# A change to a kernel

A Trainium2 kernel in raw Bass. Each change is traced through the code before it is run; then its result is given, and at the end why.

## The inputs

From the reference program:

~~~python
kernel_name = 'mk_decoder_postln_d1_seqx_r8_5469e0'
~~~

The reference program's inputs, by name, type and shape:

~~~text
x: float32 [16, 64, 512]
ctx_4096: float32 [16, 64, 512]
L0_attn_Wq: float32 [512, 512]
L0_attn_Wk: float32 [512, 128]
L0_attn_Wv: float32 [512, 128]
L0_attn_Wo: float32 [512, 512]
L0_xattn_Wq: float32 [512, 64]
L0_xattn_Wkv: float32 [1024, 64]
L0_xattn_Wout: float32 [64, 512]
L0_xattn_b_out: float32 [64]
L0_xattn_g: float32 [1, 64, 1]
L0_ffn_gate_w: float32 [16, 512]
L0_ffn_bias: float32 [16]
L0_ffn_Wg: float32 [16, 256, 512]
L0_ffn_Wu: float32 [16, 256, 512]
L0_ffn_Wd: float32 [16, 512, 256]
L0_ffn_Sg: float32 [256, 512]
L0_ffn_Su: float32 [256, 512]
L0_ffn_Sd: float32 [512, 256]
~~~

## The kernel

This version passes the check below. Parts that the changes do not touch are left out, as marked.

~~~python
from contextlib import ExitStack
import concourse.bass as bass
import concourse.mybir as mybir
import numpy as np
F32, F16, BF16, U32 = mybir.dt.float32, mybir.dt.float16, mybir.dt.bfloat16, mybir.dt.uint32
ALU = mybir.AluOpType
ACT = mybir.ActivationFunctionType
AX = mybir.AxisListType
B, S, H = 16, 64, 512
PAIRS = B // 2
HC = H // 128
NHQ, NHKV, D = 32, 8, 16
REP = NHQ // NHKV
NKV = NHKV * D
XH, XD = 8, 64
E, TOPK, I = 16, 4, 256
EPS = 1e-5
WS = 64.0
NEG = -1e30
LANES, SUBS = 96, 2
# ... lines 21 to 28 left out
def due(count):
    return not isinstance(count, int) or count > 0
def decoder_layer(nc, d):
    ctx = ExitStack()
    with ctx:
        def sb(name, shape, dt=F32):
            return ctx.enter_context(nc.sbuf_tensor(name, shape, dt))
        pairs_stack = ExitStack()
        def sb_pairs(name, shape, dt=F32):
            return pairs_stack.enter_context(nc.sbuf_tensor(name, shape, dt))
        def sem(name):
            return ctx.enter_context(nc.semaphore(name))
        ident = sb("ident", [128, 128])
# ... lines 42 to 45 left out
        xf_l = sb("xf_l", [128, PAIRS, HC, 128], F16)
        score = sb("score", [128, PAIRS, E])
# ... lines 48 to 54 stand in the diff
        wqkv_h = sb_pairs("wqkv_h", [128, HC, 768], F16)
        wqkv_l = sb_pairs("wqkv_l", [128, HC, 768], F16)
        wo = sb_pairs("wo", [128, REP, H])
# ... lines 58 to 72 left out
        x_st = sb_pairs("x_st", [128, H])
# ... lines 74 to 76 left out
        qk_cos = sb_pairs("qk_cos", [128, NHQ + NHKV, 2, 8])
# ... lines 78 to 88 stand in the diff
        st1 = sb_pairs("st1", [128, 6])
# ... lines 90 to 99 left out
        k_e = sb_pairs("k_e", [128, 2, H])
# ... lines 101 to 104 left out
        qsum = sb_pairs("qsum", [128, 8, XH])
# ... lines 106 to 113 stand in the diff
        oc = sb_pairs("oc", [128, H])
# ... lines 115 to 121 left out
        x2_st = sb_pairs("x2_st", [128, H])
# ... lines 123 to 142 stand in the diff
        s_kx, s_kxs, s_m, s_krec, s_mts = (sem(n) for n in ("s_kx", "s_kxs", "s_m", "s_krec", "s_mts"))
        s_qmm, s_qmax, s_qsub, s_qexp, s_qsum, s_qrec = (sem(n) for n in ("s_qmm", "s_qmax", "s_qsub", "s_qexp", "s_qsum", "s_qrec"))
        s_qnorm, s_qtr, s_xq = (sem(n) for n in ("s_qnorm", "s_qtr", "s_xq"))
        s_fin, s_oc, s_osq, s_var, s_vln, s_rst = (sem(n) for n in ("s_fin", "s_oc", "s_osq", "s_var", "s_vln", "s_rst"))
        s_ln2, s_rs2, s_x2st, s_x2t, s_xfh, s_xfl, s_gate, s_score = (
            sem(n) for n in ("s_ln2", "s_rs2", "s_x2st", "s_x2t", "s_xfh", "s_xfl", "s_gate", "s_score"))
        s_y2 = sem("s_y2")
        s_zero, s_ldsh, s_x2w = sem("s_zero"), sem("s_ldsh"), sem("s_x2w")
        s_out = [sem(f"s_out{i}") for i in range(4)]
# ... lines 152 to 158 stand in the diff
            iteration(1, True, True, True)
# ... lines 160 to 166 left out
        def q_runs(j, u, lag, keys, prev):
            return keys if u - 2 - lag >= 0 else prev
        def k_tile(j, u):
            return (j, u - 1) if u >= 1 else (j - 1, 7)
# ... lines 171 to 177 stand in the diff
            @block.sync
            def _(sp):
# ... lines 180 to 183 left out
                def load_x(j):
                    if due(4 * j - 3):
                        sp.wait_ge(s_ln1, 4 * j - 3)
                    sp.dma_start(x_st[:], d["x"][bass.ds(j, 1)].rearrange("o p h -> (o p) h")).then_inc(s_ld_x, 16)
# ... lines 188 to 232 left out
            def _(pe):
                def qkv(j):
                    pe.wait_ge(s_xh, j + 1)
                    pe.wait_ge(s_xl, j + 1)
                    if due(j):
                        pe.wait_ge(s_ot, j)
                    if due(4 * j - 3):
                        pe.wait_ge(s_ln1, 4 * j - 3)
                    parts = [(xt_h, wqkv_h), (xt_h, wqkv_l), (xt_l, wqkv_h)]
                    for lo, n in ((0, 512), (512, 256)):
                        for i, (x, w) in enumerate(parts):
                            for c in range(HC):
                                mm = pe.matmul(pa[:, lo:lo + n], x[:, c, :], w[:, c, lo:lo + n],
                                               start=(i == 0 and c == 0), stop=(i == 2 and c == HC - 1))
                    mm.then_inc(s_qkv, 1)
# ... lines 248 to 298 stand in the diff
                    pe.wait_ge(s_wraw, 16 * len(RAW))
                    for h in range(XH):
                        for b in range(2):
                            mm = pe.matmul(pf[64 * b:64 * b + 64, 64 * h:64 * h + 64], wv_in[:, h, :], wout_in[:, h, :],
                                           start=True, stop=True)
                    mm.then_inc(s_setp, 1)
                def attention(j):
                    pe.wait_ge(s_wl, 2)
                    qkv(j)
                    setup()
# ... lines 309 to 318 stand in the diff
                    pe.wait_ge(s_seta, SETA)
                def k_product(j, u):
# ... lines 321 to 324 left out
                        pe.wait_ge(s_kexp, 8 * j + u)
# ... lines 326 to 337 stand in the diff
                    pe.wait_ge(s_ld_ct, 16 * (j + 1))
# ... lines 339 to 352 left out
                def q_product(j, u):
# ... lines 354 to 357 left out
                        pe.wait_ge(s_qsub, 8 * j + u)
# ... lines 359 to 370 stand in the diff
                    pe.wait_ge(s_xq, 8 * j + 8)
                    for t in range(4):
                        for b in range(2):
                            mm = pe.matmul(pf[64 * b:64 * b + 64, :], m_t[:, t, b, :], x_q[:, b, t, :],
                                           start=(t == 0), stop=(t == 3))
                    mm.then_inc(s_fin, 1)
                def variance(j):
                    pe.wait_ge(s_osq, j + 1)
                    pe.matmul(pf[:], onesbd[:], osq[:], start=True, stop=True).then_inc(s_var, 1)
# ... lines 380 to 394 left out
                def iteration(j, attend, keys, prev):
                    for u in range(8):
# ... lines 397 to 409 stand in the diff
                            if u == 0:
# ... lines 411 to 434 stand in the diff
                                turn_x2(j - 1)
                            if u == 7:
                                gate(j - 1)
                        if attend and u == 7:
# ... lines 439 to 441 left out
            def _(act):
                def split_x(j):
# ... lines 444 to 446 left out
                    act.activation(xt_h[:], xt_st[:], ACT.Copy).then_inc(s_xh, 1)
                def values(j):
                    act.wait_ge(s_rope, 4 * j + 3)
                    if due(j):
                        act.wait_ge(s_pv, j)
                    for b in range(2):
                        for g in range(2):
                            act.activation(vbd[64 * g:64 * g + 64, b, :, g, :],
                                           pa[64 * b:64 * b + 64, 640:768].rearrange("p (a g d) -> p a g d", a=4, g=2)[:, :, g, :],
# ... lines 456 to 483 stand in the diff
                    act.wait_ge(s_rs1, 2 * j + 1)
                    act.activation(rstd1[:], ln1[:], ACT.Exp, scale=-0.5).then_inc(s_rs1, 1)
                def split_c(j, b):
# ... lines 487 to 489 left out
                    act.activation(cs[64 * b:64 * b + 64, b, :], ctx_st[64 * b:64 * b + 64, :], ACT.Copy).then_inc(s_ch, 1)
                def split_x1(j, b):
                    act.wait_ge(s_ln1, 4 * j + 4)
# ... lines 493 to 507 left out
                def k_out(j, u):
                    b, dt = u // 4, u % 4
                    act.wait_ge(s_ktr, 8 * j + u + 1)
                    if u == 0:
# ... lines 512 to 518 stand in the diff
                        act.wait_ge(s_m, j)
                    act.activation(kx[:], pf[:], ACT.Copy).then_inc(s_kxs, 1)
                def q_exp(j, u):
                    act.wait_ge(s_qsub, 8 * j + u + 1)
                    act.activation(q_e[:, u % 2, :], q_e[:, u % 2, :], ACT.Exp, scale=1 / WS).then_inc(s_qexp, 1)
                def q_tout(j, u):
                    b, nt = u // 4, u % 4
                    act.wait_ge(s_qtr, 8 * j + u + 1)
                    if u == 0:
# ... lines 528 to 534 stand in the diff
                        act.wait_ge(s_ln2, 4 * j - 3)
                    act.activation(oc[:], pf[:], ACT.Identity, bias=bc[:]).then_inc(s_oc, 1)
                    act.wait_ge(s_oc, j + 1)
                    act.activation(osq[:], oc[:], ACT.Square).then_inc(s_osq, 1)
                def root_o(j):
                    act.wait_ge(s_var, j + 1)
                    act.activation(ort[:], pf[:], ACT.Ln, bias=eps[:]).then_inc(s_vln, 1)
                    act.wait_ge(s_vln, j + 1)
                    act.activation(ort[:], ort[:], ACT.Exp, scale=-0.5).then_inc(s_rst, 1)
                def root2(j):
                    act.wait_ge(s_ln2, 4 * j + 3)
                    act.activation(ln2[:], mv2[:, 1:2], ACT.Ln, bias=eps[:]).then_inc(s_rs2, 1)
# ... lines 547 to 551 left out
                def score_out(j):
                    act.wait_ge(s_gate, j + 1)
                    act.activation(score[:, bass.ds(j, 1), :].rearrange("p o e -> p (o e)"), pf[:, 0:E], ACT.Copy,
                                   scale=-1 / WS).then_inc(s_score, 1)
                def setup():
                    act.wait_ge(s_wraw, 16 * len(RAW))
                    act.activation(xwq_h[:], xw_in[:, 0, :], ACT.Copy, scale=WS).then_inc(s_seta, 1)
                    act.activation(xwk_h[:], xw_in[:, 1, :], ACT.Copy, scale=-1.0).then_inc(s_seta, 1)
                    act.activation(gw_h[:], gw_in[:], ACT.Copy, scale=WS).then_inc(s_seta, 1)
                def attention(j):
                    split_x(j)
                    setup()
# ... lines 564 to 574 stand in the diff
                    split_x1(j, 0)
                    split_x1(j, 1)
                    act.wait_ge(s_setv, SETV)
                def iteration(j, attend, keys, prev):
                    for u in range(8):
                        qj, qu = q_tile(j, u, 0)
# ... lines 581 to 588 stand in the diff
                            k_out(*k_tile(j, u))
                        if prev:
# ... lines 591 to 613 left out
                        if attend:
                            if u == 1:
# ... lines 616 to 630 stand in the diff
                    act.activation(wqkv_h[:, c:c + 2, :], w_in[:, c:c + 2, :], ACT.Copy, scale=WS).then_inc(s_wh, 1)
                walk(act, attention, iteration)
            @block.vector
            def _(dve):
                def rotate(j):
                    dve.wait_ge(s_qkv, j + 1)
                    if due(j):
                        dve.wait_ge(s_qkt, j)
                    qk = pa[:, 0:H + NKV].rearrange("p (a b c) -> p a b c", b=2, c=8)
                    n = NHQ + NHKV
                    dve.tensor_tensor(qk_cos[:].rearrange("p a b c -> p a (b c)"), qk.rearrange("p a b c -> p a (b c)"),
                                      rope[:, 0, :].unsqueeze(1).to_broadcast([128, n, 16]), ALU.mult).then_inc(s_rope, 1)
                    for half in range(2):
                        dve.tensor_tensor(qk_sin[:, :, half, :], qk[:, :, 1 - half, :],
                                          rope[:, 1, 8 * half:8 * half + 8].unsqueeze(1).to_broadcast([128, n, 8]),
                                          ALU.mult).then_inc(s_rope, 1)
                    dve.wait_ge(s_rope, 4 * j + 3)
# ... lines 648 to 678 stand in the diff
                    dve.memset(pause[:], 0.0)
                    dve.bn_aggr(mv1[:], st1[:]).then_inc(s_ln1, 1)
                def norm1(j):
                    dve.wait_ge(s_rs1, 2 * j + 2)
                    dve.tensor_scalar(xres[:, bass.ds(j, 1), :].rearrange("p o h -> p (o h)"), y1[:], mv1[:, 0:1], rstd1[:],
                                      ALU.subtract, ALU.mult).then_inc(s_ln1, 1)
                def k_max(j, u):
# ... lines 686 to 688 left out
                    dve.tensor_reduce(kmx[:, u:u + 1], pk[:, 0:512], AX.X, ALU.min).then_inc(s_kmax, 1)
# ... lines 690 to 740 left out
                def setup():
                    dve.wait_ge(s_const, 16 * len(CONSTS))
                    dve.tensor_copy(mask_q[:], mask_q_in).then_inc(s_setv, 1)
                    dve.tensor_copy(mask_k[:], mask_k_in).then_inc(s_setv, 1)
                    dve.wait_ge(s_wraw, 16 * len(RAW))
                    dve.tensor_reduce(bmean[:], xvec[:, 2:2 + XD], AX.X, ALU.add).then_inc(s_setv, 1)
                    dve.wait_ge(s_seta, SETA)
                    for raw, hi, lo in ((xw_in[:, 0, :], xwq_h[:], xwq_l[:]), (gw_in[:], gw_h[:], gw_l[:])):
                        dve.scalar_tensor_tensor(lo, raw, WS, hi, ALU.mult, ALU.subtract).then_inc(s_setv, 1)
                    dve.scalar_tensor_tensor(xwk_l[:], xw_in[:, 1, :], -1.0, xwk_h[:], ALU.mult, ALU.subtract).then_inc(s_setv, 1)
                def setup_values():
# ... lines 752 to 760 stand in the diff
                                          pmean[rows, :].unsqueeze(2).to_broadcast([64, XH, XD]), ALU.subtract).then_inc(s_setv, 1)
                def attention(j):
                    setup()
                    rotate(j)
# ... lines 765 to 774 stand in the diff
                    for u in range(8):
                        qj, qu = q_tile(j, u, 0)
                        tj, tu = q_tile(j, u, 1)
                        if u == 0 and prev:
# ... lines 779 to 796 left out
                        if attend:
                            if u == 1:
                                rotate(j + 1)
# ... lines 800 to 817 stand in the diff
                                             ALU.mult, ALU.subtract).then_inc(s_wl, 1)
# ... lines 819 to 828 stand in the diff
                    pool.tensor_tensor(q, q, qrec[:, u, :].unsqueeze(2).to_broadcast([128, XH, XD]),
                                       ALU.mult).then_inc(s_qnorm, 1)
# ... lines 831 to 840 left out
                def split_c(j, b):
# ... lines 842 to 844 left out
                    pool.tensor_tensor(cs[64 - 64 * b:128 - 64 * b, b, :], ctx_st[64 * b:64 * b + 64, :],
                                       cs[64 * b:64 * b + 64, b, :], ALU.subtract).then_inc(s_cl, 1)
                def split_x1(j, b):
# ... lines 848 to 850 left out
                    pool.tensor_tensor(xs[64 - 64 * b:128 - 64 * b, b, :],
                                       xres[64 * b:64 * b + 64, bass.ds(j, 1), :].rearrange("p o h -> p (o h)"),
# ... lines 853 to 861 stand in the diff
                    pool.wait_ge(s_cl, 2 * j + 2)
# ... lines 863 to 866 left out
                def iteration(j, attend, keys, prev):
                    for u in range(8):
                        tj, tu = q_tile(j, u, 1)
# ... lines 870 to 881 left out
                        if keys and prev:
# ... lines 883 to 886 left out
                                split_c(j, 1)
# ... lines 888 to 895 stand in the diff
                                split_c(j + 1, 0)
                        if prev and u == 7:
# ... lines 898 to 903 stand in the diff
        z = sb("z", [128, 2, I])
# ... lines 905 to 921 left out
        ones = sb("ones", [128, 128], F16)
        sel = sb("sel", [128, PAIRS, E], F16)
        mask = sb("mask", [128, PAIRS, TOPK, E])
        top = sb("top", [128, PAIRS, 8])
# ... lines 926 to 945 left out
        earlier = sb("earlier", [128, E, E])
# ... lines 947 to 974 left out
        PIECES = [(0, GUC // 2), (GUC // 2, GUC)]
# ... lines 976 to 982 left out
        with nc.Block() as block:
# ... lines 984 to 1034 left out
            def _(pe):
                def shared(tiles):
                    first, behind = tiles[0], tiles[-1] + 1
# ... lines 1038 to 1146 left out
            def _(act):
# ... lines 1148 to 1152 left out
                def shared(tiles):
                    first, behind = tiles[0], tiles[-1] + 1
# ... lines 1155 to 1170 left out
                def split_gu(s, piece):
                    lo, hi = PIECES[piece]
# ... lines 1173 to 1252 left out
            def _(dve):
# ... lines 1254 to 1358 left out
                def split_gu(s, piece):
                    lo, hi = PIECES[piece]
                    dve.scalar_tensor_tensor(w_l[:, s, lo:hi], gu_raw[:, s, lo:hi], WS, w_h[:, s, lo:hi],
                                             ALU.mult, ALU.subtract).then_inc(s_gul, 1)
                def split_x(h, sub):
                    hi = xg_h[:, h, :, LANES * sub:LANES * sub + LANES]
# ... lines 1365 to 1457 left out
def layouts(i):
# ... lines 1459 to 1462 left out
    wo = i["L0_attn_Wo"].reshape(NHKV, REP, D, H).transpose(1, 0, 2, 3).reshape(REP, 128, H)
# ... lines 1464 to 1468 left out
    ang = (np.arange(S, dtype=np.float32)[:, None] * inv[None, :]).astype(np.float32)
    cos, sin = np.cos(ang) / np.float32(WS), np.sin(ang) / np.float32(WS)
    rope = np.stack([np.concatenate([cos, cos], 1), np.concatenate([-sin, sin], 1)], 1)
    q = np.arange(S)
# ... lines 1473 to 1478 stand in the diff
    gu, down = gu.reshape(E + 1, 128, -1), down.reshape(E + 1, 128, -1)
    return {
        "wgu": c(gu[1:].reshape(E * 128, -1)), "wdn": c(down[1:].reshape(E * 128, -1)), "wsh": c(np.concatenate([gu[0], down[0]], 1)),
        "tri": np.triu(np.ones((128, 128), np.float16), 1),
# ... lines 1483 to 1488 left out
        "xw": c(np.stack([dup(i["L0_xattn_Wq"].T), dup(xwkv[:H].T)], 1)),
        "wv": c(xwkv[H:].reshape(XH, XD, XD).transpose(1, 0, 2)),
        "wout": c(i["L0_xattn_Wout"].T.reshape(XH, XD, XD).transpose(1, 0, 2)),
        "xvec": c(np.concatenate([dup(b[:, None]), dup(g[:, None]), np.broadcast_to(b, (128, XD))], 1)),
# ... lines 1493 to 1499 stand in the diff
def kernel(**inputs):
    import concourse.bacc as bacc
    from concourse.bass_utils import run_bass_kernel_spmd
    arrays = {f"{n}_dram": a for n, a in layouts({n: np.asarray(a) for n, a in inputs.items()}).items()}
# ... lines 1504 to 1509 left out
~~~

## The check

Each version is built for the chip and then run in the instruction-level simulator with its race detector on. The run must end, and the outputs must be finite and agree with the reference within bounds. A version can fail by a data race, a semaphore race, a deadlock, NaN or inf, wrong values, a read of memory that it has not written, or a refusal by the build. The simulator fills memory that was never written with NaN and refuses most reads of bytes that still belong to an earlier tile.

## Change 1, to the kernel above

~~~diff
--- before.py
+++ after.py
@@ -48,7 +48,11 @@
         sh_raw_t = sb("sh_raw", [128, WEXP])
         before = sb("before", [128, E, E])
         rope = sb_pairs("rope", [128, 2, 16])
-        kmask = sb_pairs("kmask", [128, NHKV])
+        kmask = sb_pairs("kmask", [128, 2])
+        ones_gd = sb_pairs("ones_gd", [128, 2 * D])
+        identb = sb_pairs("identb", [128, 128], BF16)
+        pick_g = sb_pairs("pick_g", [128, 4, 128], BF16)
+        bias_t = sb_pairs("bias_t", [128, 512], BF16)
         mask_q = sb_pairs("mask_q", [128, 128], BF16)
         mask_k = sb_pairs("mask_k", [128, NHKV, S], BF16)
         onesbd = sb_pairs("onesbd", [128, 128])
@@ -78,11 +82,10 @@
         qk_sin = sb_pairs("qk_sin", [128, NHQ + NHKV, 2, 8])
         vbd = sb_pairs("vbd", [128, 2, 4, 2, D])
         q_t = sb_pairs("q_t", [128, 2, REP, S])
-        kbd = sb_pairs("kbd", [128, 2, NHKV, S])
-        prob = sb_pairs("prob", [128, 2, 16, S])
-        amax = sb_pairs("amax", [128, 2, 16])
-        asum = sb_pairs("asum", [128, 2, 16])
-        arec = sb_pairs("arec", [128, 2, 16])
+        kbd = sb_pairs("kbd", [128, 2, 2, S])
+        amax = sb_pairs("amax", [128, 2, 4, 4])
+        shift = sb_pairs("shift", [128, 2, 128, 2], BF16)
+        arec = sb_pairs("arec", [128, 512])
         prob_t = sb_pairs("prob_t", [128, 2, 4, 256])
         o_t = sb_pairs("o_t", [128, REP, 2, S])
         y1 = sb_pairs("y1", [128, H])
@@ -106,8 +109,9 @@
         qrec = sb_pairs("qrec", [128, 8, XH])
         q_e = sb_pairs("q_e", [128, 2, H])
         x_q = sb_pairs("x_q", [128, 2, 4, H])
-        mask_q_in = prob[:].rearrange("p b g m -> p (b g m)")[:, 0:128]
-        mask_k_in = prob[:, 1, 0:NHKV, :]
+        staged = prob_t[:].rearrange("p b g c -> p (b g c)")
+        mask_q_in, mask_k_in = staged[:, 0:128], staged[:, 128:640].rearrange("p (g m) -> p g m", m=S)
+        pick_in, bias_in = staged[:, 640:1152].rearrange("p (g m) -> p g m", m=128), staged[:, 1152:1664]
         zero = sb_pairs("zero", [128, H])
         w_in = k_t[:].rearrange("p b t c -> p (b t c)")[:, 0:HC * 768].rearrange("p (c n) -> p c n", c=HC)
         xw_in = x_q[:].rearrange("p b t c -> p (b t c)")[:, 0:2 * H].rearrange("p (c n) -> p c n", c=2)
@@ -123,20 +127,18 @@
         sh_raw = sh_raw_t[:]
         x2_rows = nc.dram_tensor("x2_rows", (B * S, H), F32, kind="Internal").ap()
         y_rows = nc.dram_tensor("y_rows", (TILES * LANES, H), F32, kind="Internal").ap()
-        pa = ctx.enter_context(nc.psum_tensor("pa", [128, 1536], F32))
-        pf = ctx.enter_context(nc.psum_tensor("pf", [128, 512], F32))
-        pk = ctx.enter_context(nc.psum_tensor("pk", [128, 1024], F32))
-        px = ctx.enter_context(nc.psum_tensor("px", [128, 1024], F32))
-        pgu = pk[:].rearrange("p (i c) -> p i c", i=2)
-        py = px[:].rearrange("p (i c) -> p i c", i=2)
-        pzt = pf[:, 0:256]
+        pa = pairs_stack.enter_context(nc.psum_tensor("pa", [128, 2048], F32))
+        pf = pairs_stack.enter_context(nc.psum_tensor("pf", [128, 512], F32))
+        pk = pairs_stack.enter_context(nc.psum_tensor("pk", [128, 512], F32))
+        px = pairs_stack.enter_context(nc.psum_tensor("px", [128, 512], F32))
+        pt = pairs_stack.enter_context(nc.psum_tensor("pt", [128, 512], F32))
         s_const, s_wraw, s_wqkv, s_wh, s_wl = (sem(n) for n in ("s_const", "s_wraw", "s_wqkv", "s_wh", "s_wl"))
-        s_setv, s_setp, s_seta = sem("s_setv"), sem("s_setp"), sem("s_seta")
+        s_setv, s_setp, s_seta, s_setg = sem("s_setv"), sem("s_setp"), sem("s_seta"), sem("s_setg")
         s_ld_xt, s_ld_x, s_ld_c, s_ld_ct = (sem(n) for n in ("s_ld_xt", "s_ld_x", "s_ld_c", "s_ld_ct"))
         s_xh, s_xl, s_qkv, s_rope, s_vbd = (sem(n) for n in ("s_xh", "s_xl", "s_qkv", "s_rope", "s_vbd"))
         s_qkt, s_qts, s_kbd, s_sc = (sem(n) for n in ("s_qkt", "s_qts", "s_kbd", "s_sc"))
-        s_amax, s_asub, s_aexp, s_asum, s_arec = (sem(n) for n in ("s_amax", "s_asub", "s_aexp", "s_asum", "s_arec"))
-        s_anorm, s_pt, s_pts, s_pv, s_ot, s_wo = (sem(n) for n in ("s_anorm", "s_pt", "s_pts", "s_pv", "s_ot", "s_wo"))
+        s_amax, s_shift, s_sht, s_bias, s_sct, s_aexp = (sem(n) for n in ("s_amax", "s_shift", "s_sht", "s_bias", "s_sct", "s_aexp"))
+        s_pv, s_aln, s_arec, s_ot, s_wo = (sem(n) for n in ("s_pv", "s_aln", "s_arec", "s_ot", "s_wo"))
         s_ln1, s_rs1 = sem("s_ln1"), sem("s_rs1")
         s_ch, s_cl, s_x1h, s_x1l = (sem(n) for n in ("s_ch", "s_cl", "s_x1h", "s_x1l"))
         s_kmm, s_kmax, s_kexp, s_ktr, s_kts = (sem(n) for n in ("s_kmm", "s_kmax", "s_kexp", "s_ktr", "s_kts"))
@@ -152,7 +154,7 @@
         s_route, s_gu, s_sg, s_z, s_zh, s_zl, s_y, s_acc = (
             sem(n) for n in ("s_route", "s_gu", "s_sg", "s_z", "s_zh", "s_zl", "s_y", "s_acc"))
         s_stat3, s_rs3, s_norm3 = sem("s_stat3"), sem("s_rs3"), sem("s_norm3")
-        SETA, SETV, SETM = 3, 15, 10
+        SETA, SETV, SETM, SETG = 3, 16, 11, 3
         def walk(eng, attention, iteration):
             attention(0)
             iteration(0, True, True, False)
@@ -171,7 +173,7 @@
         def k_runs(u, keys, prev):
             return keys if u >= 1 else prev
         CONSTS = [("ident", ident), ("rope", rope), ("kmask", kmask), ("mask_q", mask_q_in), ("mask_k", mask_k_in),
-                  ("onesbd", onesbd)]
+                  ("onesbd", onesbd), ("ones_gd", ones_gd), ("pick_g", pick_in), ("bias_t", bias_in)]
         RAW = [("wo", wo), ("xw", xw_in), ("wv", wv_in), ("wout", wout_in), ("xvec", xvec),
                ("gw", gw_in), ("gbias", gbias), ("before", before)]
         with nc.Block() as block:
@@ -248,51 +250,57 @@
                 def turn_qk(j):
                     pe.wait_ge(s_rope, 4 * j + 4)
                     for r in range(REP):
-                        pe.transpose(pa[:, 1024 + 128 * r:1152 + 128 * r],
+                        pe.transpose(pa[:, 1536 + 128 * r:1664 + 128 * r],
                                      qk_cos[:, :, :, :].rearrange("p a b c -> p (a b c)")[:, 128 * r:128 * r + 128], ident[:])
+                    pe.transpose(pa[:, 1024:1152],
+                                 qk_cos[:, :, :, :].rearrange("p a b c -> p (a b c)")[:, H:H + NKV], ident[:]).then_inc(s_qkt, 1)
+                def scores(j):
+                    pe.wait_ge(s_qts, j + 1)
+                    pe.wait_ge(s_kbd, j + 1)
                     pe.wait_ge(s_vbd, 4 * j + 4)
-                    pe.transpose(pa[:, 768:896],
-                                 qk_cos[:, :, :, :].rearrange("p a b c -> p (a b c)")[:, H:H + NKV], ident[:]).then_inc(s_qkt, 1)
-                def scores(j, b):
-                    if b == 0:
-                        pe.wait_ge(s_qts, j + 1)
-                        pe.wait_ge(s_kbd, j + 1)
-                    else:
-                        pe.wait_ge(s_asub, 2 * j + 1)
-                    for rp in range(2):
-                        out = pa[:, 512 * rp:512 * rp + 512]
-                        pe.matmul(out, mask_q[:], mask_k[:].rearrange("p g m -> p (g m)"), start=True, stop=False)
-                        mm = pe.matmul(out, q_t[:, b, 2 * rp:2 * rp + 2, :].rearrange("p r q -> p (r q)"),
-                                       kbd[:, b].rearrange("p g m -> p (g m)"), start=False, stop=True)
+                    for g in range(4):
+                        pe.matmul(pa[:, 512 * g:512 * g + 512], mask_q[:], mask_k[:].rearrange("p g m -> p (g m)"),
+                                  start=True, stop=False)
+                    for b in range(2):
+                        for rp in range(2):
+                            for g in range(4):
+                                lo, rows = 512 * g + 256 * b, slice(32 * g, 32 * g + 32)
+                                out = pa[:, lo:lo + 256].rearrange("p (i r m) -> p r i m", i=2, r=2)[:, rp]
+                                mm = pe.matmul(out, q_t[rows, b, 2 * rp:2 * rp + 2, :].rearrange("p r q -> p (r q)"),
+                                               kbd[rows, b].rearrange("p i m -> p (i m)"), start=False, stop=(b == 1 and rp == 1))
                     mm.then_inc(s_sc, 1)
-                PT_BANK = [1024, 0, 512, 1024]
-                def turn_prob(j, t):
-                    b, half = t // 2, t % 2
-                    pe.wait_ge(s_anorm, 2 * j + b + 1)
-                    if t == 1:
-                        pe.wait_ge(s_asub, 2 * j + 2)
-                    if t == 3:
-                        pe.wait_ge(s_pts, 4 * j + 1)
-                    for g in range(2):
-                        gp = 2 * half + g
+                def turn_shift(j):
+                    pe.wait_ge(s_shift, 2 * j + 2)
+                    for b in range(2):
                         for rp in range(2):
-                            lo = PT_BANK[t] + 256 * g + 128 * rp
-                            mm = pe.transpose(pa[:, lo:lo + 128],
-                                              prob[:, b, 8 * rp + 2 * gp:8 * rp + 2 * gp + 2, :].rearrange("p g m -> p (g m)"),
-                                              ident[:])
-                    mm.then_inc(s_pt, 1)
+                            lo = 256 * b + 128 * rp
+                            mm = pe.matmul(pa[:, lo:lo + 128], shift[:, b, :, rp], identb[:], start=True, stop=True)
+                    mm.then_inc(s_sht, 1)
+                def scores_t(j):
+                    pe.wait_ge(s_bias, j + 1)
+                    for g in range(4):
+                        pe.matmul(pa[:, 512 * g:512 * g + 512], pick_g[:, g, :], bias_t[:], start=True, stop=False)
+                    for b in range(2):
+                        for g in range(4):
+                            lo, rows = 512 * g + 256 * b, slice(32 * g, 32 * g + 32)
+                            mm = pe.matmul(pa[:, lo:lo + 256], kbd[rows, b].rearrange("p i m -> p (i m)"),
+                                           q_t[rows, b].rearrange("p r q -> p (r q)"), start=False, stop=(b == 1))
+                    mm.then_inc(s_sct, 1)
                 def weigh_values(j):
+                    pe.wait_ge(s_aexp, 2 * j + 2)
                     for b in range(2):
-                        pe.wait_ge(s_pts, 4 * j + 2 * b + 2)
                         for gp in range(4):
-                            mm = pe.matmul(pa[32 * gp:32 * gp + 32, 256 * b:256 * b + 256],
-                                           vbd[:, b, gp].rearrange("p g d -> p (g d)"), prob_t[:, b, gp, :],
+                            pe.matmul(pa[32 * gp:32 * gp + 32, 256 * b:256 * b + 256],
+                                      vbd[:, b, gp].rearrange("p g d -> p (g d)"), prob_t[:, b, gp, :], start=True, stop=True)
+                    for b in range(2):
+                        for gp in range(4):
+                            mm = pe.matmul(pa[32 * gp:32 * gp + 32, 512 + 256 * b:768 + 256 * b], ones_gd[:], prob_t[:, b, gp, :],
                                            start=True, stop=True)
                     mm.then_inc(s_pv, 1)
                 def out_proj(j):
                     pe.wait_ge(s_ot, j + 1)
                     for r in range(REP):
-                        mm = pe.matmul(pa[:, 512:1024], o_t[:, r].rearrange("p b q -> p (b q)"), wo[:, r, :],
+                        mm = pe.matmul(pa[:, 1024:1536], o_t[:, r].rearrange("p b q -> p (b q)"), wo[:, r, :],
                                        start=(r == 0), stop=(r == REP - 1))
                     mm.then_inc(s_wo, 1)
                 def setup():
@@ -309,10 +317,10 @@
                     pe.wait_ge(s_const, 16 * len(CONSTS))
                     turn_qk(j)
                     pe.wait_ge(s_setv, SETM)
-                    scores(j, 0)
-                    scores(j, 1)
-                    for t in range(4):
-                        turn_prob(j, t)
+                    scores(j)
+                    pe.wait_ge(s_setg, SETG)
+                    turn_shift(j)
+                    scores_t(j)
                     weigh_values(j)
                     out_proj(j)
                     pe.wait_ge(s_setv, SETV)
@@ -326,12 +334,14 @@
                     pe.matmul(pk[:, 0:512], xwk_h[:, 128 * dt:128 * dt + 128], cs[:, b, :], start=True, stop=False)
                     pe.matmul(pk[:, 0:512], xwk_l[:, 128 * dt:128 * dt + 128], cs[:, b, :], start=False,
                               stop=True).then_inc(s_kmm, 1)
-                def k_turn(j, u):
+                def k_turn(j, u, behind):
                     pe.wait_ge(s_kexp, 8 * j + u + 1)
-                    if due(8 * j + u):
+                    if due(behind):
+                        pe.wait_ge(s_xq, behind)
+                    elif due(8 * j + u):
                         pe.wait_ge(s_kts, 8 * j + u)
                     for t in range(4):
-                        mm = pe.transpose(pk[:, 512 + 128 * t:640 + 128 * t], k_e[:, u % 2, 128 * t:128 * t + 128], ident[:])
+                        mm = pe.transpose(pt[:, 128 * t:128 * t + 128], k_e[:, u % 2, 128 * t:128 * t + 128], ident[:])
                     mm.then_inc(s_ktr, 1)
                 def k_contract(j):
                     pe.wait_ge(s_kts, 8 * j + 8)
@@ -359,12 +369,14 @@
                     pe.matmul(px[:, 0:512], xs[:, b, 128 * nt:128 * nt + 128], xwq_h[:], start=True, stop=False)
                     pe.matmul(px[:, 0:512], xs[:, b, 128 * nt:128 * nt + 128], xwq_l[:], start=False,
                               stop=True).then_inc(s_qmm, 1)
-                def q_turn(j, u):
+                def q_turn(j, u, behind):
                     pe.wait_ge(s_qnorm, 8 * j + u + 1)
-                    if due(8 * j + u):
+                    if due(behind):
+                        pe.wait_ge(s_kts, behind)
+                    else:
                         pe.wait_ge(s_xq, 8 * j + u)
                     for t in range(4):
-                        mm = pe.transpose(px[:, 512 + 128 * t:640 + 128 * t], q_e[:, u % 2, 128 * t:128 * t + 128], ident[:])
+                        mm = pe.transpose(pt[:, 128 * t:128 * t + 128], q_e[:, u % 2, 128 * t:128 * t + 128], ident[:])
                     mm.then_inc(s_qtr, 1)
                 def final(j):
                     pe.wait_ge(s_mts, j + 1)
@@ -397,13 +409,17 @@
                         qj, qu = q_tile(j, u, 0)
                         tj, tu = q_tile(j, u, 2)
                         if q_runs(j, u, 2, keys, prev):
-                            q_turn(tj, tu)
+                            q_turn(tj, tu, 8 * j + u - 1 if keys or u == 0 else 0)
                         if keys:
                             k_product(j, u)
-                        if k_runs(u, keys, prev):
-                            k_turn(*k_tile(j, u))
+                        if attend and u == 5:
+                            scores_t(j + 1)
                         if q_runs(j, u, 0, keys, prev):
                             q_product(qj, qu)
+                        if prev and u == 4:
+                            final(j - 1)
+                        if k_runs(u, keys, prev):
+                            k_turn(*k_tile(j, u), 8 * j + u - 3)
                         if prev and u == 5:
                             variance(j - 1)
                         if prev:
@@ -411,24 +427,16 @@
                                 k_contract(j - 1)
                             if u == 2:
                                 k_matrix(j - 1)
-                            if u == 4:
-                                final(j - 1)
                         if attend:
                             if u == 1:
                                 qkv(j + 1)
                             if u == 2:
                                 turn_qk(j + 1)
                             if u == 3:
-                                scores(j + 1, 0)
+                                scores(j + 1)
                             if u == 4:
-                                scores(j + 1, 1)
-                            if u == 5:
-                                turn_prob(j + 1, 0)
-                                turn_prob(j + 1, 1)
+                                turn_shift(j + 1)
                             if u == 6:
-                                turn_prob(j + 1, 2)
-                                turn_prob(j + 1, 3)
-                            if u == 7:
                                 weigh_values(j + 1)
                         if prev:
                             if u == 6:
@@ -456,28 +464,26 @@
                                            ACT.Copy, scale=1 / WS).then_inc(s_vbd, 1)
                 def q_out(j):
                     act.wait_ge(s_qkt, j + 1)
-                    if due(2 * j):
-                        act.wait_ge(s_sc, 2 * j)
+                    if due(j):
+                        act.wait_ge(s_sct, j)
                     act.activation(q_t[:].rearrange("p b r q -> p r b q"),
-                                   pa[:, 1024:1536].rearrange("p (r b q) -> p r b q", r=REP, b=2), ACT.Copy).then_inc(s_qts, 1)
+                                   pa[:, 1536:2048].rearrange("p (r b q) -> p r b q", r=REP, b=2), ACT.Copy).then_inc(s_qts, 1)
+                def shift_out(j):
+                    act.wait_ge(s_sht, j + 1)
+                    act.activation(bias_t[64:128, :], pa[64:128, 0:512], ACT.Copy).then_inc(s_bias, 1)
                 def a_exp(j, b):
-                    act.wait_ge(s_asub, 2 * j + b + 1)
-                    act.activation(prob[:, b], prob[:, b], ACT.Exp, scale=D ** -0.5).then_inc(s_aexp, 1)
-                PT_BANK = [1024, 0, 512, 1024]
-                def prob_out(j, t):
-                    b, half = t // 2, t % 2
-                    act.wait_ge(s_pt, 4 * j + t + 1)
-                    if t == 0:
-                        if due(j):
-                            act.wait_ge(s_pv, j)
-                    act.activation(prob_t[:, b, 2 * half:2 * half + 2, :].rearrange("p g c -> p (g c)"),
-                                   pa[:, PT_BANK[t]:PT_BANK[t] + 512], ACT.Copy).then_inc(s_pts, 1)
-                def o_out(j):
+                    act.wait_ge(s_sct, j + 1)
+                    if due(j):
+                        act.wait_ge(s_pv, j)
+                    act.activation(prob_t[:, b], pa[:].rearrange("p (g b c) -> p g b c", g=4, b=2)[:, :, b, :],
+                                   ACT.Exp, scale=D ** -0.5).then_inc(s_aexp, 1)
+                def a_total(j):
                     act.wait_ge(s_pv, j + 1)
                     if due(j):
-                        act.wait_ge(s_wo, j)
-                    act.activation(o_t[:].rearrange("p r b q -> p b r q"),
-                                   pa[:, 0:512].rearrange("p (b r q) -> p b r q", r=REP, b=2), ACT.Copy).then_inc(s_ot, 1)
+                        act.wait_ge(s_ot, j)
+                    act.activation(arec[:], pa[:, 512:1024], ACT.Ln).then_inc(s_aln, 1)
+                    act.wait_ge(s_aln, j + 1)
+                    act.activation(arec[:], arec[:], ACT.Exp, scale=-1.0).then_inc(s_arec, 1)
                 def root1(j):
                     act.wait_ge(s_ln1, 4 * j + 3)
                     act.activation(ln1[:], mv1[:, 1:2], ACT.Ln, bias=eps[:]).then_inc(s_rs1, 1)
@@ -512,7 +518,7 @@
                         if due(j):
                             act.wait_ge(s_kx, j)
                     act.activation(k_t[:, b, :, 128 * dt:128 * dt + 128],
-                                   pk[:, 512:1024].rearrange("p (t c) -> p t c", t=4), ACT.Copy).then_inc(s_kts, 1)
+                                   pt[:].rearrange("p (t c) -> p t c", t=4), ACT.Copy).then_inc(s_kts, 1)
                 def kx_out(j):
                     act.wait_ge(s_kx, j + 1)
                     if due(j):
@@ -528,7 +534,7 @@
                         if due(j):
                             act.wait_ge(s_fin, j)
                     act.activation(x_q[:, b, :, 128 * nt:128 * nt + 128],
-                                   px[:, 512:1024].rearrange("p (t c) -> p t c", t=4), ACT.Copy).then_inc(s_xq, 1)
+                                   pt[:].rearrange("p (t c) -> p t c", t=4), ACT.Copy).then_inc(s_xq, 1)
                 def centre(j):
                     act.wait_ge(s_fin, j + 1)
                     if due(4 * j - 3):
@@ -564,11 +570,11 @@
                     act.wait_ge(s_setv, SETM)
                     values(j)
                     q_out(j)
+                    shift_out(j)
+                    act.wait_ge(s_setg, SETG)
                     a_exp(j, 0)
                     a_exp(j, 1)
-                    for t in range(4):
-                        prob_out(j, t)
-                    o_out(j)
+                    a_total(j)
                     split_c(j, 0)
                     split_c(j, 1)
                     root1(j)
@@ -581,8 +587,8 @@
                         tj, tu = q_tile(j, u, 2)
                         if attend and u == 0:
                             split_x(j + 1)
-                        if attend and u == 7:
-                            o_out(j + 1)
+                        if attend and u == 5:
+                            shift_out(j + 1)
                         if q_runs(j, u, 2, keys, prev):
                             q_tout(tj, tu)
                         if k_runs(u, keys, prev):
@@ -616,15 +622,12 @@
                                 values(j + 1)
                             if u == 2:
                                 q_out(j + 1)
-                            if u in (3, 4):
-                                a_exp(j + 1, u - 3)
                             if u == 5:
-                                prob_out(j + 1, 0)
-                                prob_out(j + 1, 1)
+                                a_exp(j + 1, 0)
+                                a_exp(j + 1, 1)
                             if u == 6:
                                 split_c(j + 1, 0)
-                                prob_out(j + 1, 2)
-                                prob_out(j + 1, 3)
+                                a_total(j + 1)
                 act.preload_act_table_set("natural_log_exp_and_others")
                 act.wait_ge(s_wqkv, 16)
                 for c in range(0, HC, 2):
@@ -648,31 +651,36 @@
                     dve.tensor_tensor(qk_cos[:], qk_cos[:], qk_sin[:], ALU.add).then_inc(s_rope, 1)
                 def key_blocks(j):
                     dve.wait_ge(s_qkt, j + 1)
-                    if due(2 * j):
-                        dve.wait_ge(s_sc, 2 * j)
+                    if due(j):
+                        dve.wait_ge(s_sct, j)
                     dve.tensor_tensor(kbd[:],
-                                      pa[:, 768:896].rearrange("p (b m) -> p b m", b=2).unsqueeze(2).to_broadcast([128, 2, NHKV, S]),
-                                      kmask[:].unsqueeze(1).unsqueeze(3).to_broadcast([128, 2, NHKV, S]), ALU.mult).then_inc(s_kbd, 1)
-                def a_softmax(j, b):
-                    sc = pa[:, 0:1024].rearrange("p (g m) -> p g m", m=S)
-                    dve.wait_ge(s_sc, 2 * j + b + 1)
-                    dve.tensor_reduce(amax[:, b, :], sc, AX.X, ALU.max).then_inc(s_amax, 1)
-                    dve.wait_ge(s_amax, 2 * j + b + 1)
-                    if due(4 * j - 2 + 2 * b):
-                        dve.wait_ge(s_pt, 4 * j - 2 + 2 * b)
-                    dve.tensor_tensor(prob[:, b], sc, amax[:, b, :].unsqueeze(2).to_broadcast([128, 16, S]),
-                                      ALU.subtract).then_inc(s_asub, 1)
-                def a_total(j, b):
-                    dve.wait_ge(s_aexp, 2 * j + b + 1)
-                    dve.tensor_reduce(asum[:, b, :], prob[:, b], AX.X, ALU.add).then_inc(s_asum, 1)
-                    dve.wait_ge(s_asum, 2 * j + b + 1)
-                    if due(2 * j - 1 + b):
-                        dve.wait_ge(s_anorm, 2 * j - 1 + b)
-                    dve.reciprocal(arec[:, b, :], asum[:, b, :]).then_inc(s_arec, 1)
+                                      pa[:, 1024:1152].rearrange("p (b m) -> p b m", b=2).unsqueeze(2).to_broadcast([128, 2, 2, S]),
+                                      kmask[:].unsqueeze(1).unsqueeze(3).to_broadcast([128, 2, 2, S]), ALU.mult).then_inc(s_kbd, 1)
+                def a_max(j):
+                    sc = pa[:].rearrange("p (g b x m) -> p g b x m", g=4, b=2, m=S)
+                    dve.wait_ge(s_sc, j + 1)
+                    if due(j):
+                        dve.wait_ge(s_sht, j)
+                    for b in range(2):
+                        dve.tensor_reduce(amax[:, b], sc[:, :, b], AX.X, ALU.max).then_inc(s_amax, 1)
+                    top = amax[:].rearrange("p b g x -> p b (g x)")
+                    hi = shift[:, :, 64:72, :].rearrange("p b c r -> p b (c r)")
+                    lo = shift[:, :, 96:104, :].rearrange("p b c r -> p b (c r)")
+                    dve.wait_ge(s_amax, 2 * j + 2)
+                    dve.tensor_scalar(hi, top, -1.0, None, ALU.mult).then_inc(s_shift, 1)
+                    dve.wait_ge(s_shift, 2 * j + 1)
+                    dve.scalar_tensor_tensor(lo, top, -1.0, hi, ALU.mult, ALU.subtract).then_inc(s_shift, 1)
+                def o_norm(j):
+                    dve.wait_ge(s_arec, j + 1)
+                    if due(j):
+                        dve.wait_ge(s_wo, j)
+                    dve.tensor_tensor(o_t[:].rearrange("p r b q -> p b r q"),
+                                      pa[:, 0:512].rearrange("p (b r q) -> p b r q", r=REP, b=2),
+                                      arec[:].rearrange("p (b r q) -> p b r q", r=REP, b=2), ALU.mult).then_inc(s_ot, 1)
                 def norm1_stats(j):
                     dve.wait_ge(s_wo, j + 1)
                     dve.wait_ge(s_ld_x, 16 * (j + 1))
-                    dve.tensor_tensor(y1[:], pa[:, 512:1024], x_st[:], ALU.add).then_inc(s_ln1, 1)
+                    dve.tensor_tensor(y1[:], pa[:, 1024:1536], x_st[:], ALU.add).then_inc(s_ln1, 1)
                     dve.wait_ge(s_ln1, 4 * j + 1)
                     dve.bn_stats(st1[:], y1[:]).then_inc(s_ln1, 1)
                     dve.wait_ge(s_ln1, 4 * j + 2)
@@ -752,9 +760,9 @@
                     dve.wait_ge(s_setp, 1)
                     dve.tensor_reduce(pmean[:], pf[:].rearrange("p (h o) -> p h o", o=XD), AX.X, ALU.add).then_inc(s_setv, 1)
                     dve.scalar_tensor_tensor(bc[:], bmean[:], -1 / XD, xvec[:, 0:1], ALU.mult, ALU.add).then_inc(s_setv, 1)
-                    dve.wait_ge(s_setv, 11)
+                    dve.wait_ge(s_setv, 12)
                     dve.tensor_scalar(pmean[:], pmean[:], 1 / XD, None, ALU.mult).then_inc(s_setv, 1)
-                    dve.wait_ge(s_setv, 13)
+                    dve.wait_ge(s_setv, 14)
                     for b in range(2):
                         rows = slice(64 * b, 64 * b + 64)
                         dve.tensor_tensor(pbd[rows, :, b, :], pf[rows, :].rearrange("p (h o) -> p h o", o=XD),
@@ -765,10 +773,8 @@
                     key_blocks(j)
                     setup_values()
                     dve.wait_ge(s_setv, SETM)
-                    for b in range(2):
-                        a_softmax(j, b)
-                    for b in range(2):
-                        a_total(j, b)
+                    a_max(j)
+                    o_norm(j)
                     norm1_stats(j)
                     norm1(j)
                 def iteration(j, attend, keys, prev):
@@ -800,18 +806,16 @@
                             if u == 2:
                                 key_blocks(j + 1)
                             if u == 3:
-                                a_softmax(j + 1, 0)
-                            if u == 4:
-                                a_total(j + 1, 0)
-                                a_softmax(j + 1, 1)
-                            if u == 5:
-                                a_total(j + 1, 1)
+                                a_max(j + 1)
+                            if u == 7:
+                                o_norm(j + 1)
                         if prev and u == 5:
                             norm2_stats(j - 1)
                 dve.memset(vbd[:], 0.0).then_inc(s_setv, 1)
                 dve.memset(zero[:], 0.0).then_inc(s_setv, 1)
                 dve.memset(pbd[:], 0.0).then_inc(s_setv, 1)
                 dve.memset(eps[:], EPS).then_inc(s_setv, 1)
+                dve.memset(shift[:], 0.0).then_inc(s_setv, 1)
                 for c in range(0, HC, 2):
                     dve.wait_ge(s_wh, c // 2 + 1)
                     dve.scalar_tensor_tensor(wqkv_l[:, c:c + 2, :], w_in[:, c:c + 2, :], WS, wqkv_h[:, c:c + 2, :],
@@ -819,10 +823,11 @@
                 walk(dve, attention, iteration)
             @block.gpsimd
             def _(pool):
-                def a_norm(j, b):
-                    pool.wait_ge(s_arec, 2 * j + b + 1)
-                    pool.tensor_tensor(prob[:, b], prob[:, b], arec[:, b, :].unsqueeze(2).to_broadcast([128, 16, S]),
-                                       ALU.mult).then_inc(s_anorm, 1)
+                def setup():
+                    pool.wait_ge(s_const, 16 * len(CONSTS))
+                    pool.tensor_copy(identb[:], ident[:]).then_inc(s_setg, 1)
+                    pool.tensor_copy(pick_g[:], pick_in).then_inc(s_setg, 1)
+                    pool.tensor_copy(bias_t[0:64, :], bias_in[0:64, :]).then_inc(s_setg, 1)
                 def q_norm(j, u):
                     pool.wait_ge(s_qrec, 8 * j + u + 1)
                     q = q_e[:, u % 2, :].rearrange("p (h d) -> p h d", d=XD)
@@ -853,9 +858,7 @@
                                        xs[64 * b:64 * b + 64, b, :], ALU.subtract).then_inc(s_x1l, 1)
                 def attention(j):
                     split_x(j)
-                    a_norm(j, 0)
-                    a_norm(j, 1)
-                    pool.wait_ge(s_anorm, 2 * j + 2)
+                    setup()
                     split_c(j, 0)
                     pool.wait_ge(s_cl, 2 * j + 1)
                     split_c(j, 1)
@@ -888,8 +891,6 @@
                             if u in (1, 2):
                                 split_x1(j, u - 1)
                         if attend:
-                            if u in (4, 5):
-                                a_norm(j + 1, u - 4)
                             if u == 6:
                                 if due(8 * j + u - 2):
                                     pool.wait_ge(s_qnorm, 8 * j + u - 2)
@@ -898,6 +899,13 @@
                             keep_x2(j - 1)
                 walk(pool, attention, iteration)
         pairs_stack.close()
+        pa = ctx.enter_context(nc.psum_tensor("pa_r", [128, 1536], F32))
+        pf = ctx.enter_context(nc.psum_tensor("pf_r", [128, 512], F32))
+        pk = ctx.enter_context(nc.psum_tensor("pk_r", [128, 1024], F32))
+        px = ctx.enter_context(nc.psum_tensor("px_r", [128, 1024], F32))
+        pgu = pk[:].rearrange("p (i c) -> p i c", i=2)
+        py = px[:].rearrange("p (i c) -> p i c", i=2)
+        pzt = pf[:, 0:256]
         w_h = sb("w_h", [128, 2, WEXP], F16)
         w_l = sb("w_l", [128, 2, WEXP], F16)
         sg = sb("sg", [128, 2, I])
@@ -1473,6 +1481,14 @@
     mask_k = np.where(q[None, :] > q[:, None], np.float32(NEG), np.float32(0))[:, None, :].repeat(NHKV, 1)
     mask_q = np.tile(np.eye(S, dtype=np.float32), (1, 2))
     mask_q, mask_k = (np.concatenate([m, np.zeros_like(m)], 0) for m in (mask_q, mask_k))
+    pick_g = np.zeros((128, 4, 2, S), np.float32)
+    for gp in range(4):
+        for half in range(2):
+            pick_g[0:S, gp, half] = np.eye(S)
+            pick_g[[64 + 2 * gp + half, 96 + 2 * gp + half], gp, half] = 1
+    pick_g = pick_g.reshape(128, 4, 128)
+    bias_t = np.where(q[:, None] > q[None, :], np.float32(NEG), np.float32(0))[:, None, :].repeat(2 * REP, 1).reshape(S, 512)
+    bias_t = np.concatenate([bias_t, np.zeros_like(bias_t)], 0)
     wg, wu, wd = (np.concatenate([i["L0_ffn_S" + n][None], i["L0_ffn_W" + n]], 0) for n in "gud")
     gu = np.stack([wg, wu], 1).transpose(0, 3, 1, 2).reshape(E + 1, HC, 128, 2 * I).transpose(0, 2, 1, 3)
     down = wd.transpose(0, 2, 1).reshape(E + 1, I // 128, 128, H).transpose(0, 2, 1, 3)
@@ -1493,7 +1509,9 @@
         "gw": c(i["L0_ffn_gate_w"].T.reshape(HC, 128, E).transpose(1, 0, 2)),
         "gbias": c(np.broadcast_to(i["L0_ffn_bias"], (128, E))),
         "ident": np.eye(128, dtype=np.float32), "rope": c(dup(rope)),
-        "kmask": c(np.repeat(np.eye(NHKV, dtype=np.float32), D, 0)),
+        "kmask": c(np.tile(np.repeat(np.eye(2, dtype=np.float32), D, 0), (4, 1))),
+        "ones_gd": c(np.kron(np.eye(2, dtype=np.float32), np.ones((S, D), np.float32))),
+        "pick_g": c(pick_g), "bias_t": c(bias_t),
         "mask_q": c(mask_q), "mask_k": c(mask_k),
         "onesbd": c(np.kron(np.eye(2, dtype=np.float32), np.full((S, S), 1 / S, np.float32))),
     }
~~~

### Trace

1. The hunks, in order.
   - SBUF: `kmask` becomes [128,2], `kbd` [128,2,2,S], `amax` [128,2,4,4], `arec` [128,512]. `prob` and `asum` go; `ones_gd`, `identb`, `pick_g`, `bias_t`, `shift` arrive. Constants stage in `prob_t`.
   - PSUM: `pa` 2048, and `pf`, `pk`, `px`, `pt` 512 each, on `pairs_stack`; `pa_r` and the rest are allocated after the close.
   - Semaphores and counts: `s_shift, s_sht, s_bias, s_sct, s_aln, s_setg` added, five removed; SETV 16, SETM 11, SETG 3; CONSTS has nine entries.
   - PE: new `turn_qk`, `scores`, `turn_shift`, `scores_t`, `weigh_values`; `k_turn` and `q_turn` share `pt`; `final` and `k_turn` move.
   - ACT: `shift_out`, `a_exp`, `a_total`. DVE: `key_blocks`, `a_max`, `o_norm`, setup counts. Pool: `setup` replaces `a_norm`.
   - Host: `pick_g`, `bias_t`, `kmask`, `ones_gd`.

2. Space. `pa` takes four banks and the other four tensors one each: eight, all of PSUM. The second phase takes 3+1+2+2 = 8 after `pairs_stack.close()`. In SBUF, `prob` (8192 bytes) and three quarters of `kbd` (3072) go; the additions are 128+256+1024+1024+1024 plus about 2 KiB for `arec`. The total falls.

3. Staging. The slices end at 1664 of the 2048 floats of `prob_t`. Could `a_exp(0,0)` overwrite constants still being read? The DVE copies are inside SETM and the Pool copies inside SETG; ACT waits `s_setv, SETM` and `s_setg, SETG` before `a_exp`. Closed.

4. Setup counts. Five memsets, then `mask_q`, `mask_k`, `bmean`, two `lo` and `xwk_l` give 11 = SETM. `pmean` is 12, `bc` 13, the scaled `pmean` 14, two `pbd` 16 = SETV. Waits 12 and 14 cover the reduce and the scaling. `shift`'s memset lies within SETM, which DVE waits for before `a_max`. Pool covers `identb`, `pick_g` and `bias_t[0:64]`; PE waits SETG before `turn_shift(0)`.

5. Layout of `scores`. `q_t` has partition 16·kv+d, so rows 32g..32g+31 hold heads 2g and 2g+1; `kmask` marks head parity, giving `kbd` columns (i m). Output is bank g, column 256b+128i+64rp+m. `sc` as (g b x m) has x = 2i+rp. `amax` flattened is 4g+2i+rp, and `shift[:, :, 64:72, :]` flattened is 2·(2g+i)+rp: it matches. The out view is [128,2,64] against a moving operand of 128 columns; the element counts agree. The Trainium skill does not say whether a builder wants equal ranks, so a small doubt stays.

6. Do row tiles share a bank at once? The Trainium skill's PSUM page warns that different row tiles writing one bank × quadrant collide. Here g fixes both rows 32g and bank g, so 32-row tiles never share a bank. The full-height mask matmul precedes them and uses every row group. Each bank has one `start=True` over all partitions and 512 columns; later matmuls accumulate. Start partition 96 is among the 0/32/64/96 the tensor page names.

7. Layout of `scores_t`. `turn_shift` multiplies `shift[:, b, :, rp]` transposed by identity: row 64+2g+i, column 256b+128rp+(r q), holds the high part of −max, and row 96+2g+i the low part. `pick_g` sets those two rows and the 64-row identity for (half, m). `bias_t[0:64]` holds NEG for m > q over (b r q). The result is partition 64i+m, columns (b r q). Unwritten rows? `shift` was zeroed, so all of `bias_t[64:128]` is finite. Exp of 0.25·(s−max) is at most about 1, and masked terms give 0.

8. Values. `vbd` is (g m) by (g d); `ones_gd` sums the same halves. Outputs land at 32gp with columns (b r q), and `o_norm` regroups them for `wo`. Each sum includes the maximum's term, near 1, so `Ln` is finite. Both stages fit `natural_log_exp_and_others`. `o_norm` has one PSUM input and one SBUF input: legal.

9. Banks of `pa` through a pair. `qkv` writes banks 0 and 1. `turn_qk` writes 2 and 3 after `s_rope` 4j+4 while ACT's `values` may read bank 1: disjoint. DVE reads bank 2, ACT bank 3. `scores` waits `s_qts`, `s_kbd`, `s_vbd` 4j+4, so all three readers are done. `turn_shift` waits for both shift writes, hence both maxima. `scores_t` waits `s_bias`; `a_exp` waits `s_sct`; `weigh_values` waits `s_aexp` 2j+2. ACT reads bank 1, then DVE bank 0 after `s_arec`. `out_proj` writes bank 2, and next `qkv` waits `s_ot` and the y1 read in `s_ln1` 4j-3. Closed.

10. Reuse across pairs. `q_t` and `kbd` wait `s_sct, j`; `shift` waits `s_sht, j`; `prob_t` and `vbd` wait `s_pv, j`; `arec` waits `s_ot, j`; `o_t` waits `s_wo, j`. `bias_t` has no wait of its own: `s_sht` j+1 follows `scores(j)`, which follows `s_kbd` j+1, which follows `s_sct` j. Covered. Same-engine chains on `amax`, `shift` and `arec` each carry waits.

11. Sharing `pt`. At trip (j,u), q index is 8j+u−4 and k index 8j+u−1. `q_turn` needs k index 8j+u−2 read, s_kts ≥ 8j+u−1: the argument. `k_turn` needs s_xq ≥ 8j+u−3: the argument. First iteration, u=1,2,3: behind is −2,−1,0, so k waits s_kts none,1,2. At u=4, q waits s_kts 3 and k waits s_xq 1. In the drain, `keys` false, u=1: q waits only s_xq 8j−3, though k index 8j−1 was written at u=0. The printed `if u == 0:` puts `k_contract(j - 1)` there, waiting s_kts 8j earlier on PE. Closed.

12. Deadlock. At u=4, `k_turn` waits s_xq 8j+1, whose `q_tout` needs `s_fin, j`. `final(j - 1)` now precedes `k_turn`, so the loop opens. At u=5, `scores_t` waits `shift_out`, first in ACT's trip, fed by `turn_shift` of u=4. At u=6, `a_total` waits `weigh_values`, fed by `a_exp` of u=5. At u=7, `o_norm` feeds `out_proj` at PE's end. DVE's `norm1_stats` call lies in unprinted lines; `split_x1(j, …)` at u=1,2 under `keys and prev` is consistent with it falling in the next iteration.

13. Removed waits. `a_norm`'s wait in Pool's attention went with `a_norm`. The old `s_vbd` wait in `turn_qk` moved to `scores`. Unprinted users of the upper halves of `pk` or `px` cannot be checked.

14. Weighing. No printed line yields a fault. The riskiest new access is the shared `pt` in the drain, closed by `k_contract`'s `pe.wait_ge(s_kts, 8 * j + 8)`. Residual doubt is the strided three-dimensional matmul output and unprinted ordering. The forecast is a pass.

Verdict before the run: it passes the check (chance of passing: 77 in 100).

### Result

The version passed the check. It also gave the right result on a Trainium2 chip.

## Why change 1 passed

A near version failed with a data race:

~~~text
PsumBankConflict: PSUM bank conflict (core 0): Activation READ(pt) and the earlier PE WRITE(pt) both use PSUM bank 7, partitions 0-31, and nothing orders them: the earlier instruction is PE instruction #1783 and engine Activation is only synchronized with PE instructions through #1777.
Prior Instruction I-1439 :  PE Matmult out=[dt.float32@pt_set+384:[[512, 128], [1, 128]]] in=[dt.float32@ident_set:[[128, 128], [1, 128]], dt.float32@q_e_set+384:[[1024, 128], [1, 128]]] start_tensor_calc=True stop_tensor_calc=True is_transpose=True tile_size=(128, 128) tile_position=(0, 0)  update:S[s_qtr]++1
[cut]
~~~

From that version to this one:

~~~diff
--- before.py
+++ after.py
@@ -339,4 +339,6 @@
                     if due(behind):
                         pe.wait_ge(s_xq, behind)
+                    elif due(8 * j + u):
+                        pe.wait_ge(s_kts, 8 * j + u)
                     for t in range(4):
                         mm = pe.transpose(pt[:, 128 * t:128 * t + 128], k_e[:, u % 2, 128 * t:128 * t + 128], ident[:])
@@ -372,4 +374,6 @@
                     if due(behind):
                         pe.wait_ge(s_kts, behind)
+                    else:
+                        pe.wait_ge(s_xq, 8 * j + u)
                     for t in range(4):
                         mm = pe.transpose(pt[:, 128 * t:128 * t + 128], q_e[:, u % 2, 128 * t:128 * t + 128], ident[:])
@@ -406,5 +410,5 @@
                         tj, tu = q_tile(j, u, 2)
                         if q_runs(j, u, 2, keys, prev):
-                            q_turn(tj, tu, 8 * j + u - 1 if keys else 8 * PAIRS - (u == 0))
+                            q_turn(tj, tu, 8 * j + u - 1 if keys or u == 0 else 0)
                         if keys:
                             k_product(j, u)
~~~

The easiest place to break was the shared bank `pt` in the last iteration, where keys no longer run. While `keys` holds, `q_turn` waits for `s_kts` at 8j+u-1. ACT issues that `k_out` after the preceding `q_tout`, so the wait orders both reads.

With `keys` false and u above 0, the call passes 0, and `else: pe.wait_ge(s_xq, 8 * j + u)` makes PE wait until ACT has copied the previous query tile out. The last key tile is covered at u == 0 by `k_contract`, which waits for `s_kts` 8j+8.

The near version passed `8 * PAIRS - (u == 0)` and had no `else`. After u == 0 it waited only for `s_kts` 64, so later q turns could overwrite `pt` during the previous read. Its message names an Activation READ of `pt` against a PE WRITE that updates `s_qtr`.

Counting fits: a four-transpose q turn ending at #1777, two `q_product` matmuls, then a turn ending at #1783. The operand `q_e_set+384` is slot 0, which likely makes it trip u=2 against the read of tile 5. The rule, from the message and the Trainium skill's PSUM page, is that two engines' uses of one bank and quadrant must be ordered.

The trace in hindsight. The forecast was right. Step 11 decided it: its drain case has "q waits only s_xq 8j−3", which recounts to 61 for pair 7, tile 5, and it adds the `k_contract` wait. It tested only u=1, though, and did not follow successive q turns at u=2 and 3, where the near version likely raced. Step 14 credits the `k_contract` wait rather than the `else`. Step 12 rested on unprinted placement of `norm1_stats`, step 13 on unprinted users of `pk` and `px`. The pass settles step 5's doubt about the strided output view, which the build accepted. The chip run also gave the right result.

To carry over. When two pipelines come to share one PSUM bank, check the drain trips where one has stopped: each turn there still needs a wait on its own previous evacuation, not only on the other pipeline's count.
